# Retiming of the first layer-norm's statistics, scale factors and normalisation for the next batch in the attention schedule

A Trainium2 kernel in Tile, reviewed for correctness before it was run.

## The reference

~~~python
import numpy as np
import jax
import jax.numpy as jnp
def _softmax(x, axis=-1):
    return jax.nn.softmax(x, axis=axis)
def _gelu(x):
    return jax.nn.gelu(x, approximate=True)
def _silu(x):
    return jax.nn.silu(x)
def _sigmoid(x):
    return jax.nn.sigmoid(x)
def _layernorm(x, axis=-1, eps=1e-05):
    m = jnp.mean(x, axis=axis, keepdims=True)
    v = jnp.var(x, axis=axis, keepdims=True)
    return (x - m) / jnp.sqrt(v + eps)
def _scatter_add(tgt, idx, src, axis=0):
    return tgt.at[idx].add(src)
def _segment_sum(src, seg, n):
    return jax.ops.segment_sum(src, seg, n)
kernel_name = 'mk_seq_preln_d1_jaxref_r4_9ed6d1'
def setup_inputs(seed: int=0):
    np.random.seed(seed)
    _w = jnp.asarray
    def _L0_attn_setup():
        import jax, jax.numpy as jnp
        import numpy as np
        DIM = 256
        HEADS = 16
        DIM_HEAD = 64
        DIM_INNER = HEADS * DIM_HEAD
        def rms_norm(x, gamma):
            eps = 1e-12
            norm = jnp.maximum(jnp.linalg.norm(x, axis=-1, keepdims=True), eps)
            return x / norm * x.shape[-1] ** 0.5 * (gamma + 1.0)
        key = jax.random.key(seed)
        k1, k2, k3 = jax.random.split(key, 3)
        x = jax.random.normal(k1, (2, 512, DIM), dtype=jnp.float32)
        gamma = jnp.zeros((DIM,), dtype=jnp.float32)
        w_qkv = jax.random.normal(k2, (DIM, DIM_INNER * 3), dtype=jnp.float32) * DIM ** (-0.5)
        w_out = jax.random.normal(k3, (DIM_INNER, DIM), dtype=jnp.float32) * DIM_INNER ** (-0.5)
        return {'x': x, 'gamma': gamma, 'w_qkv': w_qkv, 'w_out': w_out}
    _L0_attn_in = _L0_attn_setup()
    def _L0_ffn_setup():
        import jax, jax.numpy as jnp
        import numpy as np
        NUM_EXPERTS = 8
        TOP_K = 2
        key = jax.random.key(seed)
        ks = jax.random.split(key, 4)
        B, S, H, F = (4, 1024, 256, 1024)
        x = jax.random.normal(ks[0], (B, S, H), dtype=jnp.float32)
        router_w = jax.random.normal(ks[1], (H, NUM_EXPERTS), dtype=jnp.float32) * 0.02
        w1 = jax.random.normal(ks[2], (H, F), dtype=jnp.float32) * 0.02
        b1 = jnp.zeros((F,), dtype=jnp.float32)
        w2 = jax.random.normal(ks[3], (F, H), dtype=jnp.float32) * 0.02
        b2 = jnp.zeros((H,), dtype=jnp.float32)
        return {'x': x, 'router_w': router_w, 'w1': w1, 'b1': b1, 'w2': w2, 'b2': b2}
    _L0_ffn_in = _L0_ffn_setup()
    _d = {'L0_attn_x': _L0_attn_in['x'], 'L0_attn_gamma': _L0_attn_in['gamma'], 'L0_attn_w_qkv': _L0_attn_in['w_qkv'], 'L0_attn_w_out': _L0_attn_in['w_out'], 'L0_ffn_router_w': _L0_ffn_in['router_w'], 'L0_ffn_w1': _L0_ffn_in['w1'], 'L0_ffn_b1': _L0_ffn_in['b1'], 'L0_ffn_w2': _L0_ffn_in['w2'], 'L0_ffn_b2': _L0_ffn_in['b2']}
    _x0 = _d['L0_attn_x']
    _d['L0_attn_x'] = jax.random.normal(jax.random.fold_in(jax.random.key(seed), 1), (8, 512, 256), dtype=_x0.dtype)
    del _x0
    return _d
def reference(L0_attn_x, L0_attn_gamma, L0_attn_w_qkv, L0_attn_w_out, L0_ffn_router_w, L0_ffn_w1, L0_ffn_b1, L0_ffn_w2, L0_ffn_b2):
    def _L0_attn_ref(x, gamma, w_qkv, w_out):
        import jax, jax.numpy as jnp
        import numpy as np
        DIM = 256
        HEADS = 16
        DIM_HEAD = 64
        DIM_INNER = HEADS * DIM_HEAD
        def rms_norm(x, gamma):
            eps = 1e-12
            norm = jnp.maximum(jnp.linalg.norm(x, axis=-1, keepdims=True), eps)
            return x / norm * x.shape[-1] ** 0.5 * (gamma + 1.0)
        b, n, _ = x.shape
        scale = DIM_HEAD ** (-0.5)
        xn = rms_norm(x, gamma)
        qkv = xn @ w_qkv
        qkv = qkv.reshape(b, n, 3, HEADS, DIM_HEAD)
        qkv = jnp.transpose(qkv, (2, 0, 3, 1, 4))
        q, k, v = (qkv[0], qkv[1], qkv[2])
        q = q * scale
        sim = jnp.einsum('bhid,bhjd->bhij', q, k)
        attn = jax.nn.softmax(sim, axis=-1)
        out = jnp.einsum('bhij,bhjd->bhid', attn, v)
        out = jnp.transpose(out, (0, 2, 1, 3)).reshape(b, n, DIM_INNER)
        return out @ w_out
    def _L0_ffn_ref(x, router_w, w1, b1, w2, b2):
        import jax, jax.numpy as jnp
        import numpy as np
        NUM_EXPERTS = 8
        TOP_K = 2
        B, S, H = x.shape
        xt = x.reshape(-1, H)
        router_logits = jnp.matmul(xt, router_w)
        router_probs = jax.nn.softmax(router_logits, axis=-1)
        top_k_probs, top_k_indices = jax.lax.top_k(router_probs, TOP_K)
        top_k_probs = top_k_probs / jnp.sum(top_k_probs, axis=-1, keepdims=True)
        one_hot = jax.nn.one_hot(top_k_indices, NUM_EXPERTS, dtype=xt.dtype)
        combine = jnp.einsum('tk,tke->te', top_k_probs, one_hot)
        expert_out = jnp.matmul(jax.nn.gelu(jnp.matmul(xt, w1) + b1), w2) + b2
        out = expert_out * jnp.sum(combine, axis=-1, keepdims=True)
        return out.reshape(B, S, H)
    x = L0_attn_x
    x = x + _L0_attn_ref(_layernorm(x, axis=-1), L0_attn_gamma, L0_attn_w_qkv, L0_attn_w_out)
    x = x + _L0_ffn_ref(_layernorm(x, axis=-1), L0_ffn_router_w, L0_ffn_w1, L0_ffn_b1, L0_ffn_w2, L0_ffn_b2)
    return x
_drawn_inputs = setup_inputs
def setup_inputs(seed=0):
    import zlib
    import numpy as np
    out = dict(_drawn_inputs(seed))
    spreads = {'L0_attn_gamma': (0.0, 0.416), 'L0_ffn_b1': (0.0, 0.1), 'L0_ffn_b2': (0.0, 0.1)}
    factors = {'L0_ffn_router_w': 8.0}
    for name, (base, spread) in spreads.items():
        noise = np.random.default_rng([zlib.crc32(name.encode()), seed]).standard_normal(out[name].shape)
        drawn = base * np.exp(spread * noise) if base else spread * noise
        out[name] = jnp.asarray(drawn.astype(out[name].dtype))
    for name, factor in factors.items():
        out[name] = (out[name] * factor).astype(out[name].dtype)
    return out
~~~

## The kernel before

This version passed the check below.

~~~python
from contextlib import ExitStack
from math import log
import concourse.bass as bass
import concourse.tile as tile
from concourse import mybir
from concourse.bass import ts
from concourse.masks import make_identity
from concourse._compat import with_exitstack
F32 = mybir.dt.float32
F32R = mybir.dt.float32r
F16 = mybir.dt.float16
BF16 = mybir.dt.bfloat16
U32 = mybir.dt.uint32
AF = mybir.ActivationFunctionType
ALU = mybir.AluOpType
AX = mybir.AxisListType
PSUM = bass.MemoryType.PSUM
DRAM = bass.MemoryType.DRAM
HEADS = 16
DH = 64
LN_EPS = 1e-5
NORM_EPS = 1e-12
P = 128
LAG = 6
RING = 2
VW = 130
WARM = 80
EARLY = 6
HLB, HTB = 4, 6
XB = 3
class Ordered:
    def __init__(self, tc, engine, on=False):
        self.tc, self.engine, self.on, self.last = tc, engine, on, None
    def __getattr__(self, name):
        method = getattr(self.engine, name)
        def issue(*args, **kw):
            i = method(*args, **kw)
            if self.on:
                if self.last is not None:
                    self.tc.add_manual_dep(
                        i.ins, self.last.name,
                        mybir.DependencyInfo(
                            mybir.DependencyClass.NoSync, mybir.DependencyReason.DATA
                        ),
                        reason="order",
                    )
            self.last = i.ins
            return i
        return issue
class Core:
    def __init__(self, tc):
        nc = tc.nc
        self.tensor = Ordered(tc, nc.tensor, True)
        self.vector, self.scalar = Ordered(tc, nc.vector), Ordered(tc, nc.scalar)
        self.gpsimd, self.sync = Ordered(tc, nc.gpsimd), Ordered(tc, nc.sync)
    def keep_order(self, on):
        for e in (self.vector, self.scalar, self.gpsimd, self.sync):
            e.on = on
@with_exitstack
def preln_block(
    ctx: ExitStack,
    tc: tile.TileContext,
    x: bass.AP,
    gamma: bass.AP,
    w_qkv: bass.AP,
    w_out: bass.AP,
    router_w: bass.AP,
    w1: bass.AP,
    b1: bass.AP,
    w2: bass.AP,
    b2: bass.AP,
    out: bass.AP,
):
    nc = Core(tc)
    nc.keep_order(True)
    B, S, D = x.shape
    INNER = HEADS * DH
    NE = router_w.shape[1]
    NF = w1.shape[1] // P
    NT = S // P
    NC = D // P
    NP = HEADS // 2
    NTA = B * NT
    const = ctx.enter_context(tc.tile_pool(name="const", bufs=1))
    stat = ctx.enter_context(tc.tile_pool(name="stat", bufs=1))
    tiny = ctx.enter_context(tc.tile_pool(name="tiny", bufs=3))
    stage = ctx.enter_context(tc.tile_pool(name="stage", bufs=6))
    dram = ctx.enter_context(tc.tile_pool(name="dram", bufs=1, space=DRAM))
    xr = x.rearrange("b (t p) d -> b p t d", p=P)
    outr = out.rearrange("b (t p) d -> b p t d", p=P)
    xs = {}
    def load_x(b, queues=(nc.sync,)):
        xs[b] = const.tile([P, NT, D], F32, tag="x", name=f"x{b}", bufs=XB)
        for i, q in enumerate(queues):
            rows = ts(i, NT // len(queues))
            q.dma_start(out=xs[b][:, rows, :], in_=xr[b][:, rows, :])
    def staged(name, src, eng, shape=(NC, 512)):
        t = stage.tile([P, *shape], F32, tag="stage", name=name)
        eng.dma_start(out=t, in_=src)
        return t
    wqkv_r = w_qkv.rearrange("(c p) f -> p c f", p=P)
    load_x(0, (nc.sync, nc.scalar))
    gam = const.tile([P, NC], F32, name="gam")
    nc.sync.dma_start(out=gam, in_=gamma.rearrange("(c p) -> p c", p=P))
    raw = {}
    for name, off, eng in (
        ("q0", 0, nc.scalar), ("k0", INNER, nc.sync), ("v0", 2 * INNER, nc.sync),
        ("v1", 2 * INNER + 512, nc.sync), ("q1", 512, nc.sync), ("k1", INNER + 512, nc.sync),
    ):
        raw[name] = staged(f"w_{name}", wqkv_r[:, :, off : off + 512], eng)
    for b in range(1, XB):
        load_x(b)
    w_r = const.tile([P, NC, NE], F32, name="w_r")
    b_1 = const.tile([P, NF], F32, name="b_1")
    b_2 = const.tile([P, D], F32, name="b_2")
    def load_small():
        nc.sync.dma_start(out=w_r, in_=router_w.rearrange("(c p) e -> p c e", p=P))
        nc.sync.dma_start(out=b_1, in_=b1.rearrange("(c p) -> p c", p=P))
        nc.sync.dma_start(out=b_2, in_=b2.partition_broadcast(P))
    ident = const.tile([P, P], F32, name="ident")
    make_identity(tc.nc, ident)
    halves = const.tile([P, 2, NT], F32, name="halves")
    nc.vector.memset(halves[:, 0, :], -0.5)
    nc.vector.memset(halves[:, 1, :], 0.5)
    ones = const.tile([P, P], F32, name="ones")
    nc.vector.memset(ones, 1.0)
    gam1 = const.tile([P, NC], F32, name="gam1")
    first = const.tile([P, 1], F32, name="first")
    nc.scalar.activation(first, ones[:, 0:1], AF.Exp)
    wqk = [const.tile([P, NC, 2, INNER], F16, name=f"wqk{i}") for i in range(2)]
    wr = const.tile([P, NC, 2 * NE], F16, name="wr")
    w1s = const.tile([P, 2, NC, NF * P], F16, name="w1s")
    w2s = const.tile([P, 2, NF, D], F16, name="w2s")
    def split(hi, lo, src, f):
        nc.scalar.activation(hi, src, AF.Copy, scale=f)
        return lambda: nc.vector.scalar_tensor_tensor(lo, src, f, hi, ALU.mult, ALU.subtract)
    sums = {}
    def square(name, col, src, scale=1.0):
        junk = e_p.tile([P, 1024], BF16, tag="sq", name="junk", bufs=1)
        nc.scalar.activation(
            junk[:, 0 : src.shape[-1]], src, AF.Square, scale=scale,
            accum_out=sums[name][:, col[0], col[1] : col[1] + 1],
        )
    def new_sums(name, k, m):
        sums[name] = stat.tile([P, k, m], F32, name=f"sums_{name}")
    def total(name):
        _, k, m = sums[name].shape
        pn = bank("pn")[:, 0 : k * m]
        nc.tensor.matmul(
            pn, ones, sums[name].rearrange("p k m -> p (k m)"), start=True, stop=True
        )
        return pn.rearrange("p (k m) -> p k m", m=m)
    def added(name, pn):
        n2 = stat.tile([P, pn.shape[1]], F32, name=f"n2_{name}")
        nc.vector.tensor_reduce(n2, pn, AX.X, ALU.add)
        return n2
    def powers(name, n2):
        v, k = nc.vector, n2.shape[1]
        n = stat.tile([P, k], F32, name=f"n_{name}")
        v.tensor_scalar(n, n2, 1e-30, 1e36, ALU.max, ALU.min)
        u = stat.tile([P, k], U32, name=f"u_{name}")
        v.tensor_scalar(u, n.bitcast(U32), 23, None, ALU.logical_shift_right)
        v.tensor_scalar(u, u, 3, None, ALU.add)
        v.tensor_scalar(u, u, 1, None, ALU.logical_shift_right)
        s = stat.tile([P, k], U32, name=f"s_{name}")
        v.tensor_scalar(s, u, -1, 202, ALU.mult, ALU.add)
        v.tensor_scalar(s, s, 23, None, ALU.logical_shift_left)
        return s.bitcast(F32), u
    def inverses(name, u):
        v = nc.vector
        si = stat.tile(list(u.shape), U32, name=f"si_{name}")
        v.tensor_scalar(si, u, 52, None, ALU.add)
        v.tensor_scalar(si, si, 23, None, ALU.logical_shift_left)
        return si.bitcast(F32)
    factors = {}
    def with_gamma(name, s):
        f = stat.tile([P, 2, NC], F32, name=f"f_{name}")
        for i in range(2):
            nc.vector.tensor_scalar(f[:, i, :], gam1, s[:, i : i + 1], None, ALU.mult)
        return f
    def find_qk(half, n2):
        v = nc.vector
        s, u = powers(f"qk{half}", added(f"qk{half}", n2))
        factors["qk", half] = with_gamma(f"qk{half}", s)
        def rest():
            ab = stat.tile([P, 2], U32, name=f"ab_{half}")
            z = stat.tile([P, 1], U32, name=f"z_{half}")
            v.tensor_tensor(z, u[:, 0:1], u[:, 1:2], ALU.add)
            v.tensor_scalar(z, z, 101, 254, ALU.add, ALU.min)
            v.tensor_scalar(ab[:, 0:1], z, 1, None, ALU.logical_shift_right)
            v.tensor_tensor(ab[:, 1:2], z, ab[:, 0:1], ALU.subtract)
            v.tensor_scalar(ab, ab, 23, None, ALU.logical_shift_left)
            factors["out", half] = ab.bitcast(F32)
        return rest
    def find_v(n2):
        s, u = powers("v", added("v", n2))
        factors["v"] = with_gamma("v", s)
        factors["1/v"] = inverses("v", u)
    def find_o(n2):
        s, u = powers("o", added("o", n2))
        factors["o"] = s
        si = inverses("o", u)
        f = stat.tile([P, 2], F32, name="f_o")
        nc.vector.tensor_tensor(f, si[:, 0:2], factors["1/v"], ALU.mult)
        factors["1/ov"], factors["1/r"] = f, si[:, 2:3]
    def find_w(n2):
        v = nc.vector
        m = added("w", n2)
        v.tensor_scalar(m, m, 1e34, None, ALU.min)
        b2 = stat.tile([P, 1], F32, name="b2_w")
        v.tensor_scalar(b2, m[:, 1:2], 2.0, None, ALU.mult)
        v.scalar_tensor_tensor(m[:, 1:2], m[:, 0:1], 512.0, b2, ALU.mult, ALU.add)
        s, u = powers("w", m)
        si = inverses("w", u)
        f = stat.tile([P, 1], F32, name="f_w")
        v.tensor_tensor(f, si[:, 1:2], si[:, 2:3], ALU.mult)
        factors["w1"], factors["1/w1"] = s[:, 0:1], si[:, 0:1]
        factors["h"], factors["w2"], factors["1/hw2"] = s[:, 1:2], s[:, 2:3], f
    x2d = [dram.tile([P, NT, D], F32, tag=f"x2_{b}", name=f"x2_{b}") for b in range(B)]
    yTd = [dram.tile([P, NC, 2, S], F16, tag=f"yT_{b}", name=f"yT_{b}") for b in range(B)]
    comb = stat.tile([P, B, NT], F32, name="comb")
    with ExitStack() as att:
        work = att.enter_context(tc.tile_pool(name="work", bufs=1))
        e_p = att.enter_context(tc.tile_pool(name="e", bufs=3))
        hl_p = att.enter_context(tc.tile_pool(name="hl", bufs=HLB))
        o_p = att.enter_context(tc.tile_pool(name="o", bufs=2))
        ps_s = att.enter_context(tc.tile_pool(name="ps_s", bufs=2, space=PSUM))
        ps_o = att.enter_context(tc.tile_pool(name="ps_o", bufs=1, space=PSUM))
        ps_m = att.enter_context(tc.tile_pool(name="ps_m", bufs=3, space=PSUM))
        QK = [
            [work.tile([P, 2, S], F16, tag=f"{n}{r}", name=f"{n}{r}") for n in ("QT", "KT")]
            for r in range(RING)
        ]
        VT = [work.tile([P, HEADS, VW], F16, tag=f"VT{r}", name=f"VT{r}") for r in range(NT)]
        wv = [work.tile([P, NC, INNER], F16, name=f"wv{i}") for i in range(2)]
        wo = [work.tile([P, NP, D], F16, name=f"wo{i}") for i in range(2)]
        xnT, O, OT, po, hT = {}, {}, {}, {}, {}
        made = {}
        def done(*what):
            made[what] = made.get(what, 0) + 1
        def need(n, *what):
            assert made.get(what, 0) == n, (what, made.get(what))
        def bank(name):
            return ps_m.tile([P, S], F32, tag="pm", name=name)
        def part_qk(n, half, c):
            i = "qk".index(n)
            hi, lo = (w[:, c, i, ts(half, 512)] for w in wqk)
            return split(hi, lo, raw[f"{n}{half}"][:, c], factors["qk", half][:, i, c : c + 1])
        def squares(name, i, key):
            for c in range(NC):
                square(name, (i, c), raw[key][:, c, :], gam1[:, c : c + 1])
        def find(fn, *args):
            pn = total(args[-1])
            return None, lambda: fn(*args[:-1], pn)
        def find_rest(fn, *args):
            pn = total(args[-1])
            return None, lambda: fn(*args[:-1], pn)()
        def split_qk1(n, c):
            part_qk(n, 1, c)()
            done("wqk")
        def split_wv(c, j):
            cols = ts(j, 512)
            f = factors["v"][:, j, c : c + 1]
            split(wv[0][:, c, cols], wv[1][:, c, cols], raw[f"v{j}"][:, c, :], f)()
            done("wv", j)
        raw_o = {}
        def load_wo(j):
            wo_r = w_out.rearrange("(c p) d -> p c d", p=P)
            raw_o[j] = staged(f"w_o{j}", wo_r[:, ts(j, 4), :], nc.sync, (4, D))
        def square_wo(j):
            square("o", (j, 0), raw_o[j].rearrange("p c d -> p (c d)"))
        def square_wr():
            square("o", (2, 0), w_r.rearrange("p c e -> p (c e)"))
        def split_wo(k):
            j, c = divmod(k, 2)
            pairs = slice(2 * k, 2 * k + 2)
            split(
                wo[0][:, pairs, :], wo[1][:, pairs, :], raw_o[j][:, 2 * c : 2 * c + 2, :],
                factors["o"][:, j : j + 1],
            )()
            done("wo", j)
        def split_wr():
            split(wr[:, :, 0:NE], wr[:, :, NE : 2 * NE], w_r, factors["o"][:, 2:3])()
            done("wr")
        norm1, norm2 = {}, {}
        def new_norm(norm, b, tag):
            norm[b] = [tiny.tile([P, NT], F32, tag=f"{n}{tag}", name=n) for n in ("nm", "ssq")]
        def square_row(nm, ssq, xt, t):
            sq = e_p.tile([P, D], F32, tag="sq", name="sq", bufs=1)
            c = slice(t, t + 1)
            nc.scalar.activation(sq, xt[:, t, :], AF.Square, bias=nm[:, c], accum_out=ssq[:, c])
        def sums1(b, t):
            if b not in norm1:
                norm1[b] = [tiny.tile([P, NT, 2], F32, tag="mv", name="mv")]
            stats = tiny.tile([P, 6], F32, tag="stats", name="stats")
            nc.vector.bn_stats(stats, xs[b][:, t, :])
            nc.vector.bn_aggr(norm1[b][0][:, t, :], stats)
        def scale1(b):
            var = norm1[b][0][:, :, 1]
            t = tiny.tile([P, 2, NT], F32, tag="pow1", name="pow1")
            nc.vector.tensor_scalar_add(t[:, 0, :], var, LN_EPS)
            nc.vector.tensor_scalar(t[:, 1, :], var, float(D), 1e-30, ALU.mult, ALU.max)
            nc.gpsimd.tensor_tensor(t, t, halves, ALU.pow)
            norm1[b] += [None, t[:, 1, :], t[:, 0, :]]
        def scale1_rest(b):
            norm, rstd = norm1[b][2:]
            nc.vector.tensor_mul(norm, norm, rstd)
            nc.vector.tensor_scalar_max(norm, norm, NORM_EPS)
            nc.vector.reciprocal(norm, norm)
            nc.vector.scalar_tensor_tensor(norm, rstd, float(D) ** 0.5, norm, ALU.mult, ALU.mult)
        xn = {}
        def normalize(norm, b, t, tag):
            if t == 0:
                xn[tag, b] = work.tile([P, NT, D], F32, tag="xn", name=f"{tag}{b}")
            nm, _, sc = norm[b][:3]
            done("xn", tag, b)
            c = slice(t, t + 1)
            mean, op = (nm[:, t, 0:1], ALU.subtract) if tag == "x" else (nm[:, c], ALU.add)
            eng = nc.vector if (tag, b) == ("x", 0) else nc.gpsimd
            eng.tensor_scalar(
                xn[tag, b][:, t, :], xs[b][:, t, :], mean, sc[:, c], op, ALU.mult
            )
        def transpose_x(b, c):
            if c == 0:
                xnT[b] = work.tile([P, NC, 2, S], F16, tag="xnT", bufs=2, name=f"xnT{b}")
            pt = bank("pt")
            need(NT, "xn", "x", b)
            for t in range(NT):
                nc.tensor.transpose(pt[:, ts(t, P)], xn["x", b][:, t, ts(c, P)], ident)
            hi, lo = xnT[b][:, c, 0, :], xnT[b][:, c, 1, :]
            return (
                lambda: nc.scalar.copy(hi, pt),
                lambda: (nc.vector.tensor_tensor(lo, pt, hi, ALU.subtract), done("xnT", b)),
            )
        PARTS = ((0, 0), (1, 0), (0, 1))
        def make_v(b, t, j):
            pm = bank("pv")
            need(NC, "xnT", b)
            need(NC, "wv", j)
            assert b == 0 or made.get(("pv", b - 1), 0) >= 16 * (j + 1)
            k = 0
            for i, m in PARTS:
                for c in range(NC):
                    nc.tensor.matmul(
                        pm, xnT[b][:, c, i, ts(t, P)], wv[m][:, c, ts(j, 512)],
                        start=(k == 0), stop=(k == 3 * NC - 1),
                    )
                    k += 1
            vt = VT[t][:, 8 * j : 8 * j + 8, :]
            src = pm.rearrange("p (h e) -> p h e", e=DH)
            return (
                lambda: nc.scalar.copy(vt[:, :, 0:DH], src),
                lambda: (
                    nc.vector.tensor_tensor(
                        vt[:, :, DH + 2 : VW], src, vt[:, :, 0:DH], ALU.subtract
                    ),
                    done("v", b, j),
                ),
            )
        def project_qk(pair, n):
            b, p = divmod(pair, NP)
            need(NC, "xnT", b)
            if p >= NP // 2:
                need(2 * NC, "wqk")
            pm = bank("pqk")
            for k in range(3 * NC):
                c, (i, m) = k % NC, PARTS[k // NC]
                nc.tensor.matmul(
                    pm, wqk[m][:, c, n, ts(p, P)], xnT[b][:, c, i, :],
                    start=(k == 0), stop=(k == 3 * NC - 1),
                )
            dst = QK[pair % RING][n]
            hi, lo = dst[:, 0, :], dst[:, 1, :]
            def high():
                f = factors["out", p // (NP // 2)][:, n : n + 1]
                nc.scalar.activation(hi, pm, AF.Copy, scale=f)
            def low():
                f = factors["out", p // (NP // 2)][:, n : n + 1]
                nc.vector.scalar_tensor_tensor(lo, pm, f, hi, ALU.mult, ALU.subtract)
                done("qk", pair)
            return high, low
        def scores(n):
            pair, t = divmod(n, NT)
            need(2, "qk", pair)
            q, k = QK[pair % RING]
            ps = ps_s.tile([P, 2, S], F32, tag="ps", name="ps")
            for j, (i, m) in enumerate(PARTS):
                for h in range(2):
                    r = ts(h, DH)
                    nc.tensor.matmul(
                        ps[:, h, :], q[r, i, ts(t, P)], k[r, m, :], start=(j == 0), stop=(j == 2)
                    )
            mx = tiny.tile([P, 2], F32, tag="mx", name="mx", bufs=4)
            e = e_p.tile([P, 2, S], F32, tag="e", name="e")
            hl = hl_p.tile([P, 2, 2, S], F16, tag="hl", name="hl")
            hT[n] = hl_p.tile([P, 2, 2, NT, P], F16, tag="hT", name="hT", bufs=HTB)
            def top():
                nc.vector.tensor_reduce(mx, ps, AX.X, ALU.max, negate=True)
            def exp():
                for h in range(2):
                    nc.scalar.activation(e[:, h, :], ps[:, h, :], AF.Exp, bias=mx[:, h : h + 1])
            def high():
                nc.scalar.copy(hl[:, 0], e)
            def low():
                for h in range(2):
                    nc.gpsimd.tensor_tensor(hl[:, 1, h], e[:, h, :], hl[:, 0, h], ALU.subtract)
                nc.sync.dma_start(
                    out=hT[n].rearrange("p i h c q -> p (i h c) q"),
                    in_=hl.rearrange("p i h s -> p (i h s)"),
                    transpose=True,
                )
            return top, exp, high, low
        def weigh(n):
            pair, t = divmod(n, NT)
            b, p = divmod(pair, NP)
            need(NT, "v", b, p // 4)
            done("pv", b)
            if t % 2 == 0:
                po[n // 2] = ps_o.tile([P, 2, 2, DH + 1], F32, tag="po", name="po")
            dst, a = po[n // 2][:, t % 2], hT.pop(n)
            for h in range(2):
                for c in range(NT):
                    v = VT[c][:, 2 * p + h, :]
                    for i, w, m in ((0, v[:, 0 : DH + 1], DH + 1), (0, v[:, DH + 2 : VW], DH),
                                    (1, v[:, 0 : DH + 1], DH + 1)):
                        nc.tensor.matmul(
                            dst[:, h, 0:m], a[:, i, h, c, :], w,
                            start=(t % 2 == 0 and h == 0 and c == 0 and i == 0 and m == DH + 1),
                            stop=(t % 2 == 1 and h == 1 and c == NT - 1 and i == 1),
                            skip_group_check=True,
                        )
        def divide(k):
            pair, t = k // 2, k % 2 * 2
            rden = tiny.tile([P, 2, 2, 1], F32, tag="rden", name="rden")
            nc.vector.reciprocal(rden, po[k][:, :, :, DH : DH + 1])
            if t == 0:
                O[pair] = o_p.tile([P, NT, 2, DH], F32, tag="O", name=f"O{pair}")
            nc.vector.tensor_tensor(
                O[pair][:, t : t + 2], po.pop(k)[:, :, :, 0:DH],
                rden.to_broadcast([P, 2, 2, DH]), ALU.mult,
            )
            done("O", pair)
        def transpose_o(pair):
            need(2, "O", pair)
            pt = bank("pot")
            o = O.pop(pair).rearrange("p t h d -> p t (h d)")
            for t in range(NT):
                nc.tensor.transpose(pt[:, ts(t, P)], o[:, t, :], ident)
            OT[pair] = work.tile([P, 2, S], F16, tag="OT", name=f"OT{pair}", bufs=8)
            hi, lo = OT[pair][:, 0, :], OT[pair][:, 1, :]
            return (
                lambda: nc.scalar.copy(hi, pt),
                lambda: (
                    nc.vector.tensor_tensor(lo, pt, hi, ALU.subtract),
                    done("o", pair // 4),
                ),
            )
        def project(b, half, t):
            pm = bank("pp")
            need(NP // 2, "o", 2 * b + half)
            need(2, "wo", half)
            k = 0
            for i, m in PARTS:
                for p in range(half * NP // 2, (half + 1) * NP // 2):
                    o = OT[b * NP + p]
                    nc.tensor.matmul(
                        pm[:, :D], o[:, i, ts(t, P)], wo[m][:, p, :],
                        start=(k == 0), stop=(k == 3 * NP // 2 - 1),
                    )
                    k += 1
            xt, f = xs[b][:, t, :], factors["1/ov"][:, half : half + 1]
            if half == 0:
                return None, lambda: nc.vector.scalar_tensor_tensor(
                    xt, pm[:, :D], f, xt, ALU.mult, ALU.add
                )
            if t == 0:
                new_norm(norm2, b, 2)
            nm = norm2[b][0][:, t : t + 1]
            def add():
                nc.vector.scalar_tensor_tensor(
                    xt, pm[:, :D], f, xt, ALU.mult, ALU.add, accum_out=nm
                )
                nc.vector.tensor_scalar_mul(nm, nm, -1.0 / D)
                if t == NT - 1:
                    nc.gpsimd.dma_start(out=x2d[b], in_=xs[b])
            return None, add
        def square2(b, t):
            square_row(*norm2[b][:2], xs[b], t)
        def scale2(b):
            t = tiny.tile([P, NT], F32, tag="pow2", name="pow2")
            nc.vector.tensor_scalar(t, norm2[b][1], 1.0 / D, LN_EPS, ALU.mult, ALU.add)
            nc.gpsimd.tensor_tensor(t, t, halves[:, 0, :], ALU.pow)
            norm2[b].append(t)
        yTs, lgT = {}, {}
        def transpose_y(b, c):
            py = bank("py")
            need(NT, "xn", "y", b)
            for t in range(NT):
                nc.tensor.transpose(py[:, ts(t, P)], xn["y", b][:, t, ts(c, P)], ident)
            yT = work.tile([P, 2, S], F16, tag="yT", name=f"yT{b}_{c}", bufs=3)
            yTs[b, c] = yT
            hi, lo = yT[:, 0, :], yT[:, 1, :]
            def high():
                nc.scalar.copy(hi, py)
            def low():
                nc.vector.tensor_tensor(lo, py, hi, ALU.subtract)
                done("yT", b)
                nc.gpsimd.dma_start(out=yTd[b][:, c], in_=yT)
            return high, low
        def router_logits(b):
            pl = bank("pl")
            need(NC, "yT", b)
            need(1, "wr")
            for c in range(NC):
                yT = yTs.pop((b, c))
                nc.tensor.matmul(
                    pl[0 : 2 * NE, :], wr[:, c, :], yT[:, 0, :],
                    start=(c == 0), stop=False, skip_group_check=True,
                )
                nc.tensor.matmul(
                    pl[0:NE, :], wr[:, c, 0:NE], yT[:, 1, :],
                    start=False, stop=(c == NC - 1), skip_group_check=True,
                )
            lgT[b] = stage.tile([P, NC, S], F32, tag="stage", name="lgT")[0 : 2 * NE, 0, :]
            f = factors["1/r"][0 : 2 * NE, :]
            return lambda: nc.scalar.activation(lgT[b], pl[0 : 2 * NE, :], AF.Copy, scale=f), None
        def transpose_logits(b):
            pr = bank("pr")
            for t in range(NT):
                nc.tensor.transpose(
                    pr[:, ts(t, 2 * NE)], lgT[b][:, ts(t, P)], ident[0 : 2 * NE, 0 : 2 * NE]
                )
            lg = tiny.tile([P, NT, 2 * NE], F32, tag="lg", name="lg")
            lgs[b] = lg
            return None, lambda: nc.vector.tensor_copy(lg, pr[:, 0 : NT * 2 * NE])
        lgs = {}
        def route(b):
            prob = tiny.tile([P, NT, NE], F32, tag="prob", name="prob")
            one = tiny.tile([P, NT, 1], F32, tag="one", name="one")
            best = tiny.tile([P, NT, 8], F32, tag="best", name="best")
            tops, v = best[:, :, 0:2], nc.vector
            ones8 = one.to_broadcast([P, NT, NE])
            def best_of(t):
                v.max(best[:, t, :], prob[:, t, :])
            return [
                lambda: v.tensor_tensor(
                    prob, lgs[b][:, :, 0:NE], lgs[b][:, :, NE : 2 * NE], ALU.add
                ),
                lambda: v.tensor_reduce(one, prob, AX.X, ALU.max),
                lambda: v.tensor_tensor(prob, prob, ones8, ALU.subtract),
                lambda: nc.scalar.activation(prob, prob, AF.Exp),
                lambda: v.tensor_reduce(one, prob, AX.X, ALU.add),
                lambda: v.reciprocal(one, one),
                lambda: v.tensor_tensor(prob, prob, ones8, ALU.mult),
                lambda: [best_of(t) for t in range(NT)],
                lambda: v.tensor_reduce(one, tops, AX.X, ALU.add),
                lambda: v.reciprocal(one, one),
                lambda: v.tensor_tensor(tops, tops, one.to_broadcast([P, NT, 2]), ALU.mult),
                lambda: v.tensor_reduce(comb[:, b, :], tops, AX.X, ALU.add),
            ]
        routes = {}
        def route_step(b, k):
            if k == 0:
                routes[b] = route(b)
            routes[b][k]()
        def both(fn, *args):
            for part in fn(*args):
                if part is not None:
                    part()
        cold = e_p.tile([P, 256], F16, tag="sq", name="cold", bufs=1)
        nc.gpsimd.memset(cold, 0.0)
        warm = bank("warm")
        for i in range(WARM):
            nc.tensor.matmul(warm[:, 0:256], cold[:, 0:P], cold, start=True, stop=True)
        for r in range(NT):
            nc.gpsimd.memset(VT[r][:, :, DH : DH + 2], 1.0)
        for t in range(NT):
            sums1(0, t)
        nc.vector.tensor_scalar_add(gam1, gam, 1.0)
        scale1(0)
        for name, k, m in (("qk0", 2, NC), ("v", 2, NC), ("qk1", 2, NC), ("o", 3, 1), ("w", 3, 2)):
            new_sums(name, k, m)
        for i in range(2):
            squares("qk0", i, "qk"[i] + "0")
        scale1_rest(0)
        for t in range(NT):
            normalize(norm1, 0, t, "x")
        squares("v", 0, "v0")
        rest = find_qk(0, total("qk0"))
        parts = [transpose_x(0, c) for c in range(NC)]
        lows = [part_qk("q", 0, c) for c in range(NC)]
        for high, _ in parts:
            high()
        lows += [part_qk("k", 0, c) for c in range(NC)]
        for _, low in parts:
            low()
        for low in lows:
            low()
        rest()
        squares("v", 1, "v1")
        for high, low in [project_qk(0, n) for n in range(2)]:
            high()
            low()
        lows = [find(find_v, "v")[1]]
        NS = B * NP * NT
        units = {}
        def at(step, pos, fn, *args):
            step += pos == "d"
            units.setdefault((step, pos), []).append((fn, args))
        def square_w(n, j):
            i = (0, 2)[n - 1]
            t = raw_w[n, j].rearrange("p c d -> p (c d)")
            square("w", (i, j), t)
        def square_b1():
            square("w", (1, 0), b_1)
            nc.vector.memset(sums["w"][:, 1, 1:2], 0.0)
        raw_w = {}
        def load_w(n, j):
            if n == 1:
                src = w1.rearrange("(c p) f -> p c f", p=P)[:, :, ts(j, 512)]
                raw_w[n, j] = staged(f"w_1{j}", src, nc.sync)
            else:
                src = w2.rearrange("(c p) d -> p c d", p=P)[:, ts(j, 4), :]
                raw_w[n, j] = staged(f"w_2{j}", src, nc.sync, (4, D))
        def split_w(n, j, i):
            t = raw_w[n, j]
            if n == 1:
                cols = ts(j, 512)
                split(w1s[:, 0, i, cols], w1s[:, 1, i, cols], t[:, i, :], factors["w1"])()
            else:
                r, q = slice(4 * j + 2 * i, 4 * j + 2 * i + 2), slice(2 * i, 2 * i + 2)
                split(w2s[:, 0, r, :], w2s[:, 1, r, :], t[:, q, :], factors["w2"])()
        for c in range(NC):
            at(0, "e", split_wv, c, 0)
            at(1, "e", split_wv, c, 1)
            at(3, "e", split_qk1, "q", c)
            at(3, "e", split_qk1, "k", c)
        for i in range(2):
            at(1, "d", squares, "qk1", i, "qk"[i] + "1")
        at(2, "b", find_rest, find_qk, 1, "qk1")
        at(2, "d", load_small)
        for j in range(2):
            at(3 + j, "d", load_wo, j)
            at(5, "d", square_wo, j)
        at(5, "d", square_wr)
        at(6, "b", find, find_o, "o")
        at(7, "d", split_wr)
        for k in range(4):
            at(8 + k, "e", split_wo, k)
        for n in (1, 2):
            for j in range(2):
                at(18 + 4 * n + 2 * j, "d", load_w, n, j)
                at(28 + 4 * n + 2 * j, "d", square_w, n, j)
                for i in range(2):
                    at(34 + 16 * n + 8 * j + 4 * i, "e", split_w, n, j, i)
        at(39, "d", square_b1)
        at(44, "b", find, find_w, "w")
        for b in range(B):
            s0 = 16 * b
            for p in range(NP):
                at(s0 + 2 * p - 2, "a", project_qk, b * NP + p, 0)
                at(s0 + 2 * p - 2, "a", project_qk, b * NP + p, 1)
                if (b, p) != (B - 1, NP - 1):
                    at(s0 + 2 * p + 1 + LAG // 2 + 1, "b", transpose_o, b * NP + p)
            for t in range(NT):
                at(s0 + (13, 13, 15, 15)[t], "a", project, b, 0, t)
                at(s0 + (3, 3, 9, 9)[t] if b else (5, 5, 7, 9)[t], "a", make_v, b, t, 1)
                at(s0 + (-5, -5, 1, 1)[t] if b else 1, "a", make_v, b, t, 0)
            if b + 1 < B:
                at(s0 + 2, "d", scale1, b + 1)
                at(s0 + 4, "d", scale1_rest, b + 1)
                for t in range(NT):
                    at(s0 + (21, 21, 23, 23)[t], "a", project, b, 1, t)
                    at(s0 + 21 + t, "d", square2, b, t)
                    at(s0 + t // 2, "d", sums1, b + 1, t)
                    at(s0 + 4 + t // 2, "d", normalize, norm1, b + 1, t, "x")
                at(s0 + 25, "d", scale2, b)
                for t in range(NT):
                    at(s0 + 27 + t // 2, "d", normalize, norm2, b, t, "y")
                if b + XB < B:
                    at(s0 + 30, "d", load_x, b + XB)
                for c in range(NC):
                    at(s0 + 30 + 2 * c, "b", transpose_y, b, c)
                    at(s0 + 6 + 2 * c, "b", transpose_x, b + 1, c)
                at(s0 + 34, "b", router_logits, b)
                at(s0 + 36, "b", transpose_logits, b)
                for k in range(12):
                    at(s0 + (38, 38, 38, 39, 40, 40, 40, 40, 41, 41, 41, 41)[k], "d", route_step, b, k)
        del units[-2, "a"]
        def run(step, pos):
            later = []
            for fn, args in units.pop((step, pos), []):
                parts = fn(*args)
                if parts and pos in "ab":
                    later.append(parts)
            return later
        def finish(later):
            for parts in later:
                for part in parts:
                    if part is not None:
                        part()
        yT, x2, hs, res, wide = {}, {}, {}, {}, {}
        def load_y(b):
            yT[b] = []
            both_c = work.tile([P, NC, 2, S], F16, tag="xnT", bufs=2, name=f"y_{b}")
            for c in range(NC):
                t = both_c[:, c]
                nc.sync.dma_start(out=t, in_=yTd[b][:, c])
                yT[b].append(t)
        def load_x2(b):
            x2[b] = hl_p.tile([P, NT, D], F32, tag="hl", name=f"x2s_{b}")
            nc.sync.dma_start(out=x2[b], in_=x2d[b])
        def expand(b, f):
            if b % 2:
                if f % 2 == 0:
                    wide[b, f // 2] = work.tile(
                        [P, 2, 2, S], F16, tag=f"VT{f // 2}", name=f"h{b}_{f}"
                    )
                t = wide[b, f // 2][:, f % 2]
            elif f < NT:
                t = work.tile([P, 2, S], F16, tag=f"{('QT', 'KT')[f % 2]}{f // 2}", name=f"h{b}_{f}")
            else:
                t = work.tile([P, 2, S], F16, tag="OT", name=f"h{b}_{f}", bufs=8)
            hs[b, f] = t[:, 0, :], t[:, 1, :]
            ph = ps_s.tile([P, 2, S], F32, tag="ps", name="ph")[:, 0, :]
            k = 0
            for i, m in PARTS:
                for c in range(NC):
                    nc.tensor.matmul(
                        ph, w1s[:, m, c, ts(f, P)], yT[b][c][:, i, :],
                        start=(k == 0), stop=(k == 3 * NC - 1),
                    )
                    k += 1
            h = e_p.tile([P, S], F32, tag="e", name="h")
            hi, lo = hs[b, f]
            def gelu():
                nc.scalar.activation(
                    h, ph, AF.Gelu_apprx_tanh, bias=b_1[:, f : f + 1], scale=factors["1/w1"]
                )
                nc.scalar.activation(hi, h, AF.Copy, scale=factors["h"])
            return gelu, lambda: nc.vector.scalar_tensor_tensor(
                lo, h, factors["h"], hi, ALU.mult, ALU.subtract
            )
        def contract(b, t):
            if t == 0:
                res[b] = hl_p.tile([P, NT, D], F32, tag="hl", name=f"res{b}")
            pf = bank("pf")
            k = 0
            for f in range(NF):
                for i, m in PARTS:
                    nc.tensor.matmul(
                        pf[:, :D], hs[b, f][i][:, ts(t, P)], w2s[:, m, f, :],
                        start=(k == 0), stop=(k == 3 * NF - 1),
                    )
                    k += 1
            r = res[b][:, t, :]
            nc.vector.scalar_tensor_tensor(
                r, pf[:, :D], factors["1/hw2"], b_2, ALU.mult, ALU.add
            )
            nc.vector.scalar_tensor_tensor(
                r, r, comb[:, b, t : t + 1], x2[b][:, t, :], ALU.mult, ALU.add
            )
            nc.sync.dma_start(out=outr[b][:, t, :], in_=r)
        ND = NS // 2
        at(ND - 4, "d", load_y, 0)
        for f in range(EARLY):
            at(ND + f // 2, "a", expand, 0, f)
        def take_lows():
            for low in lows:
                low()
            lows.clear()
        def take_highs(groups):
            for high, low in groups:
                if high is not None:
                    high()
                if low is not None:
                    lows.append(low)
        for d in range(ND + LAG // 2 + 1):
            steps = [scores(n) for n in (2 * d, 2 * d + 1)] if d < ND else []
            for top, _, _, _ in steps:
                top()
            take_lows()
            run(d, "d")
            groups = run(d, "a")
            for _, exp, _, _ in steps:
                exp()
            run(d, "e")
            take_highs(groups)
            take_lows()
            for _, _, high, low in steps:
                high()
                low()
            w = 2 * d - LAG
            if 0 <= w < NS:
                weigh(w)
                weigh(w + 1)
                divide(w // 2)
            take_highs(run(d, "b"))
            run(d, "z")
        take_lows()
        for d in range(ND + LAG // 2 + 1, ND + 30):
            for pos in "daebz":
                finish(run(d, pos))
        b = B - 1
        tail = []
        for t in range(NT):
            tail += [(both, project, b, 1, t), None]
        tail += [(square2, b, t) for t in range(NT)] + [(scale2, b), None, None]
        tail += [(normalize, norm2, b, t, "y") for t in range(NT)] + [None, None]
        for c in range(NC):
            tail += [(both, transpose_y, b, c), None]
        tail += [(both, router_logits, b), None, None, (both, transpose_logits, b), None]
        tail += [(route_step, b, k) for k in range(12)]
        nc.scalar.activation(first, ones[:, 0:1], AF.Gelu_apprx_tanh)
        later = expand(0, EARLY)
        both(transpose_o, B * NP - 1)
        finish([later])
        def step(fn, *args):
            fn(*args)
            if tail:
                item = tail.pop(0)
                if item is not None:
                    item[0](*item[1:])
        for bb in range(B + 1):
            for k in range(NT):
                for f in (2 * k, 2 * k + 1) if bb < B else ():
                    if bb or f > EARLY:
                        step(both, expand, bb, f)
                if bb > 0:
                    step(contract, bb - 1, k)
                if bb < B and k == 0:
                    load_x2(bb)
                if bb + 1 < B and k == 1:
                    load_y(bb + 1)
        assert not units, units
_INS = [
    "L0_attn_x", "L0_attn_gamma", "L0_attn_w_qkv", "L0_attn_w_out", "L0_ffn_router_w",
    "L0_ffn_w1", "L0_ffn_b1", "L0_ffn_w2", "L0_ffn_b2",
]
_OUTS = [((8, 512, 256), "float32")]
def kernel(**inputs):
    import numpy as _np
    import concourse.bacc as _bacc
    import concourse.tile as _tile
    from concourse import mybir as _mybir
    from concourse.bass_utils import run_bass_kernel_spmd as _run
    nc = _bacc.Bacc("TRN2", target_bir_lowering=False, num_devices=1)
    arrays, args = {}, []
    for name in _INS:
        a = _np.ascontiguousarray(inputs[name])
        arrays[f"in_{name}_dram"] = a
        args.append(
            nc.dram_tensor(
                f"in_{name}_dram", a.shape, _mybir.dt.from_np(a.dtype), kind="ExternalInput"
            ).ap()
        )
    for i, (shape, dtype) in enumerate(_OUTS):
        dt = _mybir.dt.from_np(_np.dtype(dtype))
        args.append(nc.dram_tensor(f"out_{i}_dram", shape, dt, kind="ExternalOutput").ap())
    with _tile.TileContext(nc, schedule_with_timeline_sim=True) as tc:
        preln_block(tc, *args)
    r = _run(nc, [arrays], core_ids=[0])
    got = tuple(r.results[0][f"out_{i}_dram"] for i in range(len(_OUTS)))
    return got[0]
~~~

## The change

The layer-norm work for batch `b + 1` is done in the shadow of batch `b`'s attention steps. The change moves that chain one step earlier: three of the four row tiles get their statistics in the first step, and `scale1`, `scale1_rest` and `normalize` each move up by one. The normalised rows are then ready sooner for `transpose_x`, which stays where it was. This leaves more slack between GpSimd's normalisation and TensorE's transposes.

~~~diff
--- before.py
+++ after.py
@@ -666,15 +666,15 @@
                 at(s0 + (13, 13, 15, 15)[t], "a", project, b, 0, t)
                 at(s0 + (3, 3, 9, 9)[t] if b else (5, 5, 7, 9)[t], "a", make_v, b, t, 1)
                 at(s0 + (-5, -5, 1, 1)[t] if b else 1, "a", make_v, b, t, 0)
             if b + 1 < B:
-                at(s0 + 2, "d", scale1, b + 1)
-                at(s0 + 4, "d", scale1_rest, b + 1)
+                at(s0 + 1, "d", scale1, b + 1)
+                at(s0 + 3, "d", scale1_rest, b + 1)
                 for t in range(NT):
                     at(s0 + (21, 21, 23, 23)[t], "a", project, b, 1, t)
                     at(s0 + 21 + t, "d", square2, b, t)
-                    at(s0 + t // 2, "d", sums1, b + 1, t)
-                    at(s0 + 4 + t // 2, "d", normalize, norm1, b + 1, t, "x")
+                    at(s0 + t // 3, "d", sums1, b + 1, t)
+                    at(s0 + 3 + t // 2, "d", normalize, norm1, b + 1, t, "x")
                 at(s0 + 25, "d", scale2, b)
                 for t in range(NT):
                     at(s0 + 27 + t // 2, "d", normalize, norm2, b, t, "y")
                 if b + XB < B:
~~~

## The check

The check is the build for the chip, then a run in the instruction-level simulator with its race detector on. The run must end, and the outputs must be finite and agree with the reference within bounds. The ways it can end:

A. it passes
B. a data race: two accesses to the same memory (SBUF, PSUM or DRAM) that nothing orders, a PSUM bank conflict among them
C. a semaphore race: a wait that different increments can meet, or an increment or clear that is not ordered with a wait and can change what the wait sees
D. deadlock or hang: instructions wait on each other for ever, whether the build finds the cycle, the simulator stops, or the run times out
E. NaN or inf turns up in an output or on the way
F. wrong values: finite, but they differ from the reference by more than the check allows
G. a read of memory that was never written or still holds another tile's data, or an access out of bounds
H. the build refuses the kernel: no space, an operand or instruction that the hardware rules do not allow, or a check of the builder such as low-precision accumulation
I. the chip stops the program with an error

## The review, before the run

Only the placement of work changes, so the review follows order inside `units` and the tiles the moved functions share. `at` adds one to every "d" step. `run` executes a list in the order of the `at` calls.

**Statistics against scale factors (least trusted).**
- Before: `sums1` ran at s0+1 (t=0,1) and s0+2 (t=2,3), and `scale1` at s0+3. All four rows were complete.
- After: `t // 3` is 0,0,0,1, so `sums1` runs at s0+1 for t=0,1,2 and at s0+2 for t=3. `scale1` is now also at s0+2.
- The tie is broken by registration. `at(s0 + 1, "d", scale1, b + 1)` stands above the `for t in range(NT)` loop that registers `sums1`. For b=0 the list at (2,"d") is: squares q1, squares k1, `scale1(1)`, `sums1(1, 3)`.

`scale1` therefore executes before the last `bn_aggr`. It takes `var = norm1[b][0][:, :, 1]`, which covers all four rows, and reads it twice on VectorE. At that point `mv[:, 3, :]` of this tile has no writer.

No later mechanism repairs this. Tile derives dependencies from trace order, so `bn_aggr` for t=3 becomes a write after the read and is made to wait. `keep_order(True)` also pins VectorE to that order. `norm1[b]` already exists from t=0, so Python raises nothing, and no `need` guards the statistics.

**What the read finds.** `mv` is in `tiny` with three slots. Batch 0 wrote all of its tile in the prologue. If batch 1 takes a fresh slot, row 3 was never written and holds the simulator's NaN fill. If it takes batch 0's released slot, the bytes still belong to the earlier tile and the read is refused. Either way the first bad event is the `tensor_scalar_add(t[:, 0, :], var, LN_EPS)` of `scale1(1)`, at d=2. If the run continued, the NaN would pass through `pow` into `rstd` and then into row tile 3 of `xn["x", 1]`. Batches 1 to 7 all have the same order. Batch 0 is safe because its prologue runs four `sums1` before `scale1(0)`.

**Checked and safe.**
- `scale1_rest` at s0+4 follows `scale1` at s0+2. In the same list it is registered before `normalize` t=0,1, and t=2,3 are at s0+5.
- `transpose_x` at s0+6 and s0+8 still meets `need(NT, "xn", "x", b)`, with four marks by s0+5.
- The single `xn` slot: `y` of batch b-1 is normalised at s0+12 and s0+13 and transposed at s0+14 and s0+16. `x` of batch b+2 first writes at s0+20. There is no overlap or slot cycle.
- `stats` has three buffers, and three `sums1` in one step are serial on VectorE. `pow1` also has three, with one use per batch.
- `xs[b + 1]` is loaded well before s0+1: the first three at the start, later ones at step 31 of an earlier batch.
- PSUM banks, matmul groups, DMA and semaphores are untouched. Tile generates all waits.
- No unit lands on a step that is never run, so `assert not units` holds.
- Shapes, dtypes and SBUF space are unchanged, so there is no new reason for a build refusal.

The doubt left is how the failure is reported: as an unwritten or stale read, or as the NaN it carries. The read comes first.

Chances: A 2%, B 1%, C 1%, D 1%, E 33%, F 3%, G 57%, H 1%, I 1%.

Forecast: G.

## The result

The version read memory that it had not written, or went out of bounds.

~~~text
RuntimeError: Attempt to read data for sbuf tensor mv_461 (id: 93) accessed memory that's partially uninitialized
~~~

## The repair

A later version passed the same check. Against the failing version:

~~~diff
--- before.py
+++ after.py
@@ -145,32 +145,32 @@
         sums[name] = stat.tile([P, k, m], F32, name=f"sums_{name}")
     def total(name):
         _, k, m = sums[name].shape
-        pn = bank("pn")[:, 0 : k * m]
+        pn = bank("pn")
         nc.tensor.matmul(
-            pn, ones, sums[name].rearrange("p k m -> p (k m)"), start=True, stop=True
+            pn[:, 0 : k * m], ones, sums[name].rearrange("p k m -> p (k m)"), start=True, stop=True
         )
-        return pn.rearrange("p (k m) -> p k m", m=m)
-    def added(name, pn):
-        n2 = stat.tile([P, pn.shape[1]], F32, name=f"n2_{name}")
-        nc.vector.tensor_reduce(n2, pn, AX.X, ALU.add)
-        return n2
-    def powers(name, n2):
-        v, k = nc.vector, n2.shape[1]
-        n = stat.tile([P, k], F32, name=f"n_{name}")
-        v.tensor_scalar(n, n2, 1e-30, 1e36, ALU.max, ALU.min)
-        u = stat.tile([P, k], U32, name=f"u_{name}")
+        return pn[:, 0 : k * m].rearrange("p (k m) -> p k m", m=m), [
+            pn[:, 128 * i : 128 * i + k] for i in range(1, 4)
+        ]
+    def added(pn):
+        nc.vector.tensor_reduce(pn[1][0], pn[0], AX.X, ALU.add)
+        return pn[1][0]
+    def powers(name, pn):
+        v, (n, u, s) = nc.vector, pn[1]
+        u, s = u.bitcast(U32), s.bitcast(U32)
+        v.tensor_scalar(n, n, 1e-30, 1e36, ALU.max, ALU.min)
         v.tensor_scalar(u, n.bitcast(U32), 23, None, ALU.logical_shift_right)
         v.tensor_scalar(u, u, 3, None, ALU.add)
         v.tensor_scalar(u, u, 1, None, ALU.logical_shift_right)
-        s = stat.tile([P, k], U32, name=f"s_{name}")
         v.tensor_scalar(s, u, -1, 202, ALU.mult, ALU.add)
-        v.tensor_scalar(s, s, 23, None, ALU.logical_shift_left)
-        return s.bitcast(F32), u
-    def inverses(name, u):
+        out = stat.tile([P, n.shape[1]], U32, name=f"s_{name}")
+        v.tensor_scalar(out, s, 23, None, ALU.logical_shift_left)
+        return out.bitcast(F32), u, s
+    def inverses(name, u, s):
         v = nc.vector
+        v.tensor_scalar(s, u, 52, None, ALU.add)
         si = stat.tile(list(u.shape), U32, name=f"si_{name}")
-        v.tensor_scalar(si, u, 52, None, ALU.add)
-        v.tensor_scalar(si, si, 23, None, ALU.logical_shift_left)
+        v.tensor_scalar(si, s, 23, None, ALU.logical_shift_left)
         return si.bitcast(F32)
     factors = {}
     def with_gamma(name, s):
@@ -180,38 +180,42 @@
         return f
     def find_qk(half, n2):
         v = nc.vector
-        s, u = powers(f"qk{half}", added(f"qk{half}", n2))
+        added(n2)
+        s, u, z = powers(f"qk{half}", n2)
         factors["qk", half] = with_gamma(f"qk{half}", s)
         def rest():
             ab = stat.tile([P, 2], U32, name=f"ab_{half}")
-            z = stat.tile([P, 1], U32, name=f"z_{half}")
-            v.tensor_tensor(z, u[:, 0:1], u[:, 1:2], ALU.add)
-            v.tensor_scalar(z, z, 101, 254, ALU.add, ALU.min)
-            v.tensor_scalar(ab[:, 0:1], z, 1, None, ALU.logical_shift_right)
-            v.tensor_tensor(ab[:, 1:2], z, ab[:, 0:1], ALU.subtract)
-            v.tensor_scalar(ab, ab, 23, None, ALU.logical_shift_left)
+            w = stat.tile([P, 1], U32, name=f"w_{half}")
+            v.tensor_copy(w, u[:, 1:2])
+            v.tensor_tensor(z[:, 0:1], u[:, 0:1], w, ALU.add)
+            v.tensor_scalar(z[:, 0:1], z[:, 0:1], 101, 254, ALU.add, ALU.min)
+            v.tensor_scalar(w, z[:, 0:1], 1, None, ALU.logical_shift_right)
+            v.tensor_tensor(u[:, 0:1], z[:, 0:1], w, ALU.subtract)
+            v.tensor_scalar(ab[:, 0:1], u[:, 0:1], 23, None, ALU.logical_shift_left)
+            v.tensor_scalar(ab[:, 1:2], w, 23, None, ALU.logical_shift_left)
             factors["out", half] = ab.bitcast(F32)
         return rest
     def find_v(n2):
-        s, u = powers("v", added("v", n2))
+        added(n2)
+        s, u, z = powers("v", n2)
         factors["v"] = with_gamma("v", s)
-        factors["1/v"] = inverses("v", u)
+        factors["1/v"] = inverses("v", u, z)
     def find_o(n2):
-        s, u = powers("o", added("o", n2))
-        factors["o"] = s
-        si = inverses("o", u)
+        added(n2)
+        factors["o"], u, z = powers("o", n2)
+        si = inverses("o", u, z)
         f = stat.tile([P, 2], F32, name="f_o")
         nc.vector.tensor_tensor(f, si[:, 0:2], factors["1/v"], ALU.mult)
         factors["1/ov"], factors["1/r"] = f, si[:, 2:3]
     def find_w(n2):
         v = nc.vector
-        m = added("w", n2)
+        m = added(n2)
+        b2 = stat.tile([P, 1], F32, name="b2_w")
         v.tensor_scalar(m, m, 1e34, None, ALU.min)
-        b2 = stat.tile([P, 1], F32, name="b2_w")
         v.tensor_scalar(b2, m[:, 1:2], 2.0, None, ALU.mult)
         v.scalar_tensor_tensor(m[:, 1:2], m[:, 0:1], 512.0, b2, ALU.mult, ALU.add)
-        s, u = powers("w", m)
-        si = inverses("w", u)
+        s, u, z = powers("w", n2)
+        si = inverses("w", u, z)
         f = stat.tile([P, 1], F32, name="f_w")
         v.tensor_tensor(f, si[:, 1:2], si[:, 2:3], ALU.mult)
         factors["w1"], factors["1/w1"] = s[:, 0:1], si[:, 0:1]
@@ -636,17 +640,17 @@
             at(3, "e", split_qk1, "q", c)
             at(3, "e", split_qk1, "k", c)
         for i in range(2):
-            at(1, "d", squares, "qk1", i, "qk"[i] + "1")
-        at(2, "b", find_rest, find_qk, 1, "qk1")
+            at(0, "d", squares, "qk1", i, "qk"[i] + "1")
+        at(1, "b", find_rest, find_qk, 1, "qk1")
         at(2, "d", load_small)
         for j in range(2):
             at(3 + j, "d", load_wo, j)
-            at(5, "d", square_wo, j)
+            at(5 + j, "d", square_wo, j)
         at(5, "d", square_wr)
-        at(6, "b", find, find_o, "o")
-        at(7, "d", split_wr)
+        at(8, "b", find, find_o, "o")
+        at(9, "d", split_wr)
         for k in range(4):
-            at(8 + k, "e", split_wo, k)
+            at(10 + (k + 1) // 2, "e", split_wo, k)
         for n in (1, 2):
             for j in range(2):
                 at(18 + 4 * n + 2 * j, "d", load_w, n, j)
@@ -665,14 +669,15 @@
             for t in range(NT):
                 at(s0 + (13, 13, 15, 15)[t], "a", project, b, 0, t)
                 at(s0 + (3, 3, 9, 9)[t] if b else (5, 5, 7, 9)[t], "a", make_v, b, t, 1)
-                at(s0 + (-5, -5, 1, 1)[t] if b else 1, "a", make_v, b, t, 0)
+                at(s0 + (-5, -5, 1, 1)[t] if b else (1, 1, 1, 2)[t], "a", make_v, b, t, 0)
             if b + 1 < B:
-                at(s0 + 1, "d", scale1, b + 1)
                 at(s0 + 3, "d", scale1_rest, b + 1)
                 for t in range(NT):
                     at(s0 + (21, 21, 23, 23)[t], "a", project, b, 1, t)
                     at(s0 + 21 + t, "d", square2, b, t)
                     at(s0 + t // 3, "d", sums1, b + 1, t)
+                    if t == NT - 1:
+                        at(s0 + 1, "d", scale1, b + 1)
                     at(s0 + 3 + t // 2, "d", normalize, norm1, b + 1, t, "x")
                 at(s0 + 25, "d", scale2, b)
                 for t in range(NT):
~~~

## Which parts matter

Each of these was run through the same check:

- only the part of the repair at lines 639 to 649 (from `at(1, "d", squares, "qk1", i, "qk"[i] + "1")`) of the failing version: read memory that it had not written, or went out of bounds, as before
- only the part of the repair at lines 668 to 676 (from `at(s0 + (-5, -5, 1, 1)[t] if b else 1, "a", make_v, b, t, 0)`) of the failing version: passed the check

## Why

**The fault.** Two lines of the change now land in the same schedule slot, in the wrong order:

- `at(s0 + 1, "d", scale1, b + 1)`
- `at(s0 + t // 3, "d", sums1, b + 1, t)`

`at` adds one to every "d" step and appends to a list. `run` executes that list in the order of registration.

For t = 0, 1, 2, 3 the value of `t // 3` is 0, 0, 0, 1. Under b = 0, with s0 = 0, the statistics of rows 0, 1 and 2 of batch 1 therefore run at step 1, and those of row 3 at step 2. `scale1(1)` is also at step 2.

The `scale1` line stands above the `for t in range(NT)` loop, so it is registered first. The list for step 2, "d", is the two `squares` of "qk1", then `scale1(1)`, then `sums1(1, 3)`.

Before the change, `t // 2` put the last rows at step 2 and `scale1` at step 3. The step number alone kept them apart, so the order of the source lines did not matter.

**How the message comes about.** `scale1` takes `var = norm1[b][0][:, :, 1]`, the variance column of all four rows of the `mv` tile. Its first instruction, `nc.vector.tensor_scalar_add(t[:, 0, :], var, LN_EPS)`, reads it.

Three rows have been written by `bn_aggr`; row 3 has not. That matches "sbuf tensor mv_461" and "partially uninitialized".

Tile cannot mend this. It takes dependencies from the order in which the code issues instructions, so the late `bn_aggr` counts as a write that must follow the read. `keep_order(True)` pins VectorE to the same order. No `need` call guards the statistics.

Batch 0 is unaffected, because its prologue runs all four `sums1` before `scale1(0)`. By this order the first faulty call is the one for batch 1. The message does not name the batch.

**The repair.** The part at lines 668 to 676 alone passed the check, so it decides. It removes the early line and puts `at(s0 + 1, "d", scale1, b + 1)` inside the loop under `if t == NT - 1:`, after the `sums1` registration.

Step 2 then holds `sums1(1, 3)` followed by `scale1(1)`, and the read follows all four writes. This is a cure: the data is really there when it is read, and Tile sees an ordinary read after write.

The same part also moves one `make_v` of batch 0, `(1, 1, 1, 2)[t]`. That function touches `xnT`, `wv`, `VT` and a PSUM bank, and never `mv`. By the code it has nothing to do with the fault, but the `scale1` move without it was not run.

The part at lines 639 to 649, which retimes `squares`, `find_rest`, `square_wo`, `find_o`, `split_wr` and `split_wo`, failed alone as before. It does not cure the fault. The rewrite of `total`, `added`, `powers`, `inverses` and the `find_*` functions is not needed either, since the deciding part passed without it.

**Not settled.** `mv` has three slots. The message fits a slot whose row 3 was never written. What the simulator would report for a later batch on a reused slot is not shown.

## On a chip

By the code, a chip would do harm too: `scale1` would use whatever bytes lie in row 3 of `mv`, possibly an earlier batch's variance once slots rotate, and so scale the last 128 rows of batches 1 to 7 wrongly without any error. This rests on the code's order alone; no chip run is shown.

## The review in hindsight

The review was right in letter and cause. The deciding step was to evaluate `t // 3` for the four rows, add the one that `at` adds for "d", and notice that `scale1` and the last `sums1` share step s0+2. It then settled the tie by the order of registration and wrote out the list for step 2.

It also closed the two ways the order might have been saved: Tile's dependencies follow the traced order, and `need` does not cover the statistics.

One small weakness is the 33% left on E. The review itself states that "The read comes first", and the simulator stopped at that read, before any NaN was used. It also left open whether the slot would be unwritten or stale. The message's "partially uninitialized" fits the unwritten case.

## What to carry to other kernels

When a schedule table is retimed, work out the final step of every producer and consumer for each index, including any offset the table adds, and look for pairs that now share a slot. Where a slot's list runs in the order of registration, as here, that order decides within a shared slot, so follow the registering calls in the order they execute, loops included, and not the step numbers alone. A dependency tracker that works from traced order turns a misplaced read into a legal-looking write after read; it cannot restore the intended order. A reader that takes a whole tile needs all its partial writers counted before it.
